# A change to a kernel

A Trainium2 kernel in Tile. Each change is traced through the code before it is run; then its result is given, and at the end why.

## The inputs

From the reference program:

~~~python
kernel_name = 'mk_adj_preln_d2_adj_256_8f8e17'
def setup_inputs(seed: int = 0):
    np.random.seed(seed)
    _w = jnp.asarray
    def _rec_inputs():
        import jax
        import jax.numpy as jnp
        _gk = jax.random.key(seed)
        x = -0.0005207 + 1.001 * jax.random.normal(jax.random.fold_in(_gk, 1), (8, 2048, 256), jnp.float32)
        _w = (1.0 + jnp.arange(2048, dtype=jnp.float32)) ** -0.5
        _w = _w / _w.mean()
        _pij = jnp.clip(0.0078125 * _w[:, None] * _w[None, :], 0.0, 1.0)
        _a = jax.random.uniform(jax.random.fold_in(_gk, 2), (2048, 2048)) < _pij
        adj = _a.astype(jnp.int32)
        return x, adj
    x, adj = _rec_inputs()
    def _L0_gnn_setup():
        import jax, jax.numpy as jnp
        import numpy as np
        import math
        CHUNK = 256
        NUM_HEADS = 4
        EPS = 1e-05
        key = jax.random.key(seed)
        ks = jax.random.split(key, 12)
        B, N, F = (4, 2048, 256)
        x = jax.random.normal(ks[0], (B, N, F), dtype=jnp.float32)
        adj_matrix = jax.random.randint(ks[1], (N, N), 0, 2, dtype=jnp.int32)
        s = 1.0 / math.sqrt(F)
        Wq = jax.random.normal(ks[2], (F, F), dtype=jnp.float32) * s
        bq = jnp.zeros((F,), dtype=jnp.float32)
        Wk = jax.random.normal(ks[3], (F, F), dtype=jnp.float32) * s
        bk = jnp.zeros((F,), dtype=jnp.float32)
        Wv = jax.random.normal(ks[4], (F, F), dtype=jnp.float32) * s
        bv = jnp.zeros((F,), dtype=jnp.float32)
        Wo = jax.random.normal(ks[5], (F, F), dtype=jnp.float32) * s
        bo = jnp.zeros((F,), dtype=jnp.float32)
        gamma = jnp.ones((F,), dtype=jnp.float32)
        beta = jnp.zeros((F,), dtype=jnp.float32)
        return {'x': x, 'adj_matrix': adj_matrix, 'Wq': Wq, 'bq': bq, 'Wk': Wk, 'bk': bk, 'Wv': Wv, 'bv': bv, 'Wo': Wo, 'bo': bo, 'gamma': gamma, 'beta': beta}
    _L0_gnn_all = _L0_gnn_setup()
    _L0_gnn_in = {k: v for k, v in _L0_gnn_all.items() if k in ('Wq', 'bq', 'Wk', 'bk', 'Wv', 'bv', 'Wo', 'bo', 'gamma', 'beta', )}
    del _L0_gnn_all
    def _L1_gnn_setup():
        import jax, jax.numpy as jnp
        import numpy as np
        IN_F = 256
        OUT_F = 256
        ALPHA = 0.01
        NEG_INF = -1000000000.0
        key = jax.random.key(seed)
        k_inp, k_adj, k_W, k_a = jax.random.split(key, 4)
        inp = jax.random.normal(k_inp, (8, 2048, IN_F), dtype=jnp.float32)
        adj = jax.random.randint(k_adj, (2048, 2048), 0, 2, dtype=jnp.int32)
        gain = 1.414
        lim_W = gain * np.sqrt(6.0 / (IN_F + OUT_F))
        W = jax.random.uniform(k_W, (IN_F, OUT_F), minval=-lim_W, maxval=lim_W, dtype=jnp.float32)
        lim_a = gain * np.sqrt(6.0 / (2 * OUT_F + 1))
        a = jax.random.uniform(k_a, (2 * OUT_F, 1), minval=-lim_a, maxval=lim_a, dtype=jnp.float32)
        return {'inp': inp, 'adj': adj, 'W': W, 'a': a}
    _L1_gnn_all = _L1_gnn_setup()
    _L1_gnn_in = {k: v for k, v in _L1_gnn_all.items() if k in ('W', 'a', )}
    del _L1_gnn_all
    return {
        "x": x,
        "adj": adj,
        "L0_gnn_Wq": _L0_gnn_in["Wq"],
        "L0_gnn_bq": _L0_gnn_in["bq"],
        "L0_gnn_Wk": _L0_gnn_in["Wk"],
        "L0_gnn_bk": _L0_gnn_in["bk"],
        "L0_gnn_Wv": _L0_gnn_in["Wv"],
        "L0_gnn_bv": _L0_gnn_in["bv"],
        "L0_gnn_Wo": _L0_gnn_in["Wo"],
        "L0_gnn_bo": _L0_gnn_in["bo"],
        "L0_gnn_gamma": _L0_gnn_in["gamma"],
        "L0_gnn_beta": _L0_gnn_in["beta"],
        "L1_gnn_W": _L1_gnn_in["W"],
        "L1_gnn_a": _L1_gnn_in["a"],
    }
~~~

## The kernel

This version passes the check below. Parts that the changes do not touch are left out, as marked.

~~~python
from contextlib import ExitStack
import concourse.bass as bass
import concourse.tile as tile
from concourse import mybir
from concourse.masks import make_identity
from concourse._compat import with_exitstack
F32 = mybir.dt.float32
BF16 = mybir.dt.bfloat16
I32 = mybir.dt.int32
I8 = mybir.dt.int8
AF = mybir.ActivationFunctionType
ALU = mybir.AluOpType
AX = mybir.AxisListType
PSUM = bass.MemoryType.PSUM
P = 128
EPS = 1e-5
HEADS = 4
CHUNK = 256
CLIP = 10.0
# ... lines 20 to 22 left out
def gnn_two_layers(
# ... lines 24 to 38 left out
    a1: bass.AP,
    out: bass.AP,
):
    nc = tc.nc
# ... lines 43 to 48 stand in the diff
    TB = NB // P
    NNB = N // NB
    NCH = N // CHUNK
    KT = CHUNK // P
    SC = float(DH) ** 0.5
    assert F == 256 and DH == 64 and N % NB == 0 and KT == 2
    const = ctx.enter_context(tc.tile_pool(name="const", bufs=1))
    xpool = ctx.enter_context(tc.tile_pool(name="xpool", bufs=2))
    small = ctx.enter_context(tc.tile_pool(name="small", bufs=4))
    ps = ctx.enter_context(tc.tile_pool(name="ps", bufs=2, space=PSUM))
    def ps_s():
        return ps.tile([P, 2, 512], F32, tag="s", name="ps_s")
    def ps_n():
        return ps.tile([P, 512], F32, tag="n", name="ps_n")
    def ps_t():
        return ps.tile([P, 512], F32, tag="t", name="ps_t")
    turn_about = [False, 0]
# ... lines 66 to 72 left out
    def ps_h():
# ... lines 74 to 76 left out
        return halves.pop(0)
    nc.scalar.preload_act_table_set("natural_log_exp_and_others")
    work = ctx.enter_context(tc.tile_pool(name="work", bufs=2, reuse_waits="tile"))
    ident = const.tile([P, P], F32, name="ident")
# ... lines 81 to 98 stand in the diff
    nc.gpsimd.memset(g[:, :, F:F + 1], 1.0)
    def row(src):
        return bass.AP(tensor=src.tensor, offset=src.offset, ap=[[0, P], [1, F]])
# ... lines 102 to 109 left out
    def load_x(b, nb, tag, bufs):
        t = xpool.tile([P, TB, F], F32, tag=tag, name=tag, bufs=bufs)
        nc.sync.dma_start(t, x[b, nb * NB:(nb + 1) * NB, :].rearrange("(t p) f -> p t f", p=P))
        return t
# ... lines 114 to 124 stand in the diff
        for di in range(FC):
            for do in range(FC):
                k = di * FC + do
                nc.tensor.transpose(pt[:, k * P:(k + 1) * P], raw[:, do, di * P:(di + 1) * P], ident)
        nc.vector.tensor_copy(wT.rearrange("p c f -> p (c f)"), pt)
    HALF = N // 2
    def load_rows(t, half):
        rows = xpool.tile([P, HALF], I32, tag="x", name="rows", bufs=NNB)
# ... lines 133 to 140 left out
    def turn_missing(z):
        pt = ps.tile([P, 8, P], BF16, tag="t", name="ps_z")
# ... lines 143 to 145 left out
    def keep_bounds(pt, t, half):
        nc.scalar.activation(
            bounds[t // TB][:, half * 8:(half + 1) * 8, (t % TB) * P:(t % TB + 1) * P], pt, AF.Copy,
            scale=-2.0 * CLIP * SC, bias=CLIP * SC,
        )
# ... lines 151 to 159 stand in the diff
            got[i] = missing_of(got[i], *parts[i])
# ... lines 161 to 175 stand in the diff
            stats = small.tile([P, 6], F32, tag="stats", name="stats")
# ... lines 177 to 185 stand in the diff
        )
    def norm_tiles(tag, bufs):
        mv = small.tile([P, TB, 2], F32, tag="mv", name="mv")
        rn = small.tile([P, 2, TB], F32, tag=tag, name=tag, bufs=bufs)
# ... lines 190 to 198 left out
    def transposed(hns, c):
        pt = ps_m()
        for t in range(TB):
            nc.tensor.transpose(pt[:, t * P:(t + 1) * P], hns[t // 2][:, t % 2, c * P:(c + 1) * P], ident)
        return pt
    class Projection:
        def __init__(self, b):
            self.b = b
            self.q = self.k = self.v = None
            self.x, self.mv, self.rn, self.hns, self.hT = {}, {}, {}, {}, {}
        def load(self, nb):
            self.x[nb] = load_x(self.b, nb, "xp", 2)
        def stats(self, nb, tiles):
# ... lines 212 to 231 stand in the diff
        def qk(self, nb, part=None, bank=ps_m):
            cols = slice(nb * NB, (nb + 1) * NB)
            for i, (w, b_c, dst) in enumerate(((wqT, bq_c, self.q), (wkT, bk_c, self.k))):
                for do in range(FC) if part in (None, i) else ():
# ... lines 236 to 242 left out
        def values(self, nb):
            if self.v is None:
                self.v = work.tile([P, NT, F], F32, tag="v", name="v", bufs=1)
            for t2 in range(TB // 2):
# ... lines 247 to 254 left out
                t0 = nb * TB + 2 * t2
# ... lines 256 to 260 left out
    def fence(before, after):
        nop = nc.sync.nop()
        for x in before:
            tc.add_manual_dep(nop.ins, x.ins.name, SYNC, reason="both write one bank of PSUM")
# ... lines 265 to 391 stand in the diff
            self.hn0, self.pp, self.hns = {}, {}, []
        def load(self):
            self.x4 = load_x(self.proj.b, self.nb, "x", NNB)
        def residual(self, t2):
            self.hn0[t2] = normed(self.x4, self.proj.rn[self.nb], t2)
        def output(self, t2):
            ctxT = self.attention.ctxT[self.nb]
# ... lines 399 to 406 left out
        def take(self, t2):
            if t2 == 0:
                self.o4 = work.tile([P, TB, F], F32, tag="o4", name="o4", bufs=1)
                self.mv, self.rn = norm_tiles("rn", 4)
            nc.vector.tensor_tensor(
                self.o4[:, 2 * t2:2 * t2 + 2, :], self.pp[t2].rearrange("p (i f) -> p i f", i=2),
                self.hn0[t2], op=ALU.add,
            )
        def bias(self, t2):
            hn = self.hn0[t2]
# ... lines 417 to 428 stand in the diff
                )
        def gamma(self):
            nc.vector.tensor_tensor(
                self.o4, self.o4, gamma_r[:, None, :].to_broadcast([P, TB, F]), op=ALU.mult
            )
        def beta(self):
# ... lines 435 to 437 left out
        def add(self):
            nc.vector.tensor_tensor(self.x4, self.x4, self.o4, op=ALU.add)
        def stats1(self, tiles):
# ... lines 441 to 448 stand in the diff
            self.hns.append(normed(self.x4, self.rn1, t2))
        def turn1(self, c):
            self.pt = transposed(self.hns, c)
        def keep1(self, c):
            if c == 0:
                self.hT = work.tile([P, FC, NB], F32, tag="hT", name="hT")
            nc.scalar.activation(
                self.hT[:, c, :], self.pt, AF.Copy, accum_out=self.sums[:, self.nb, c:c + 1]
            )
        def values(self, t):
            pp = self.pp[t] = ps_m()
            for di in range(FC):
                nc.tensor.matmul(
                    pp[:, 0:F + 2], self.hT[:, di, t * P:(t + 1) * P], w1s[:, di, :],
                    start=di == 0, stop=di == FC - 1,
                )
        def keep(self, t):
            pp = self.pp[t]
            at = self.nb * TB + t
# ... lines 468 to 497 stand in the diff
            self.b, self.blocks, self.sd, self.sums = b, blocks, sd, sums
            self.src = {}
            self.cd = small.tile([P, 2, NT], F32, tag="cd", name="cd", bufs=2)
# ... lines 501 to 509 left out
        def total(self):
            hsum = self.hsum = small.tile([P, FC], F32, tag="hsum", name="hsum", bufs=1)
            nc.vector.tensor_reduce(hsum, self.sums.rearrange("p n c -> p c n"), AX.X, ALU.add)
        def targets(self, t0=0, t1=NT):
            d = self.sd[:, 1, t0:t1]
            nc.scalar.activation(self.cd[:, 0, t0:t1], d, AF.Exp)
            nc.scalar.activation(self.cd[:, 1, t0:t1], d, AF.Exp, scale=SLOPE, bias=negshift)
        def sources(self, nb):
            pt = ps_m() if nb < 2 or nb % 2 else ps_s()[:, 0, :]
            for i in range(TB):
                t = TB * nb + i
                nc.tensor.transpose(
                    pt[:, i * P:(i + 1) * P], self.sd[:, 0, t:t + 1].to_broadcast([P, P]), ident
                )
# ... lines 524 to 530 stand in the diff
                    w[:, i, :], self.src[nb], self.cd[:, 0, j:j + 1], self.cd[:, 1, j:j + 1],
                    op0=ALU.mult, op1=ALU.max,
                )
# ... lines 534 to 540 stand in the diff
            if nb % 2 == 0:
                return [a[:, i, :] for a in (ps_s(), ps_s()) for i in range(2)]
            return [ps_n(), ps_t(), ps_n(), ps_t()]
        def products(self, accs, w, j4):
# ... lines 545 to 553 left out
        def finish(self, nb, accs, store=False):
            x4 = self.blocks[nb].x4
            for t in range(TB):
# ... lines 557 to 566 left out
                if store:
                    at = (nb * TB + t) * P
                    nc.sync.dma_start(out[self.b, at:at + P, :], x4[:, t, :])
        def store(self, nb):
            nc.sync.dma_start(
                out[self.b, nb * NB:(nb + 1) * NB, :].rearrange("(t p) f -> p t f", p=P), self.blocks[nb].x4
            )
# ... lines 574 to 580 stand in the diff
    proj.load(0)
    for name, w in (("q", wq), ("k", wk), ("v", wv)):
        raws[name] = load_weight(w)
    bq_c = column(bq, "bq_c")
    bk_c = column(bk, "bk_c")
    bv_r = row_bcast(bv, "bv_r")
    proj.load(1)
# ... lines 588 to 593 stand in the diff
    proj.norm(0, 0)
    proj.norm(0, 1)
    proj.turn(0, 0)
    proj.turn(0, 1)
    proj.tiles()
    bo_r = row_bcast(bo, "bo_r")
# ... lines 600 to 606 stand in the diff
            keep_bounds(turn_missing(found.pop(i)), *nearest[i])
            if i + 4 < len(nearest):
                rows[i + 4] = load_rows(*nearest[i + 4])
        if nb + 1 < NNB:
            proj.norm(nb + 1, 0)
        proj.qk(nb, bank=ps_h)
        if nb + 1 < NNB:
            proj.norm(nb + 1, 1)
            for i in (2 * nb + 2, 2 * nb + 3):
                found[i] = missing_of(rows.pop(i), *nearest[i])
            if nb + 2 < NNB:
                proj.load(nb + 2)
            proj.turn(nb + 1, 0)
# ... lines 620 to 625 stand in the diff
        nc.sync.dma_start(w1s[:, :, 0:F], w1.rearrange("(c p) f -> p c f", p=P))
    def layer1_vector(i):
        a_r = work.tile([P, F], F32, tag="r", name="a_r")
        nc.sync.dma_start(a_r, row(a1[i * F:(i + 1) * F, 0]))
        prod = hn_tile("prod")
        for c in range(FC):
            nc.vector.scalar_tensor_tensor(
                prod[:, c, :], w1s[:, c, 0:F], 1.0, a_r, op0=ALU.mult, op1=ALU.mult,
# ... lines 634 to 663 stand in the diff
                at((nb + 1) * PER + n, *pieces)
# ... lines 665 to 727 stand in the diff
        last.take(1)
        if ahead:
# ... lines 730 to 761 stand in the diff
        last.keep1(1)
# ... lines 763 to 770 stand in the diff
        one.total()
        if ahead:
            ahead.qk(3, 0)
            one.targets()
            one.sources(0)
            one.sources(1)
            ahead.qk(3, 1)
            ws[0] = one.weights(0, 0)
# ... lines 779 to 793 stand in the diff
                one.sources(nb + 1)
# ... lines 795 to 808 stand in the diff
    "x", "adj", "L0_gnn_Wq", "L0_gnn_bq", "L0_gnn_Wk", "L0_gnn_bk", "L0_gnn_Wv", "L0_gnn_bv",
    "L0_gnn_Wo", "L0_gnn_bo", "L0_gnn_gamma", "L0_gnn_beta", "L1_gnn_W", "L1_gnn_a",
]
def kernel(**inputs):
# ... lines 813 to 819 left out
    for name in _INS:
        a = _np.ascontiguousarray(inputs[name])
        arrays[f"in_{name}_dram"] = a
        args.append(nc.dram_tensor(f"in_{name}_dram", a.shape, _mybir.dt.from_np(a.dtype), kind="ExternalInput").ap())
    shape = tuple(arrays["in_x_dram"].shape)
    args.append(nc.dram_tensor("out_0_dram", shape, F32, kind="ExternalOutput").ap())
# ... lines 826 to 829 left out
~~~

## The check

Each version is built for the chip and then run in the instruction-level simulator with its race detector on. The run must end, and the outputs must be finite and agree with the reference within bounds. A version can fail by a data race, a semaphore race, a deadlock, NaN or inf, wrong values, a read of memory that it has not written, or a refusal by the build. The simulator fills memory that was never written with NaN and refuses most reads of bytes that still belong to an earlier tile. Tile gives a tile its slot at its first write; tiles of one tag take their slots in the order in which the code first writes them, while other ready work may be reordered; a deadlock over slots is found when the kernel is built.

## Change 1, to the kernel above

~~~diff
--- before.py
+++ after.py
@@ -43,6 +43,7 @@
     B, N, F = x.shape
     FC = F // P
     DH = F // HEADS
+    Q = P // 4
     NP = HEADS // 2
     NT = N // P
     NB = 512
@@ -81,18 +82,28 @@
     make_identity(nc, ident)
     ident_b = const.tile([P, P], BF16, name="ident_b")
     nc.vector.tensor_copy(ident_b, ident)
-    neghalf = const.tile([P, TB], F32, name="neghalf")
-    nc.gpsimd.memset(neghalf, -0.5)
+    eps = const.tile([P, 1], F32, name="eps")
+    nc.gpsimd.memset(eps, EPS)
     negshift = const.tile([P, 1], F32, name="negshift")
     nc.gpsimd.memset(negshift, -SHIFT)
-    ones = const.tile([P, DH], F32, name="ones")
+    ones = const.tile([P, Q], F32, name="ones")
     nc.gpsimd.memset(ones, 1.0)
     wqT = const.tile([P, FC, F], F32, name="wqT")
     wkT = const.tile([P, FC, F], F32, name="wkT")
     wvT = const.tile([P, FC, F], F32, name="wvT")
     woT = const.tile([P, FC, F], F32, name="woT")
     w1s = const.tile([P, FC, F + 2], F32, name="w1s")
-    bounds = [const.tile([P, NT, NB], I8, name=f"bound{nb}") for nb in range(NNB)]
+    kept = ctx.enter_context(tc.tile_pool(name="kept", bufs=1, space=bass.MemoryType.DRAM))
+    bound_d = [kept.tile([P, NT, NB], I8, name=f"bound_d{nb}") for nb in range(NNB)]
+    bounds, bounds1 = {}, {}
+    def bound_tile():
+        return xpool.tile([P, NT, NB], I8, tag="bound", name="bound", bufs=2)
+    def fetch_bounds(nb):
+        t = bound_tile()
+        nc.sync.dma_start(t, bound_d[nb])
+        return t
+    def store_bounds(nb):
+        nc.sync.dma_start(bound_d[nb], bounds[nb])
     lone = const.tile([P, NT], F32, name="lone")
     missing = const.tile([P, NT, 2], F32, name="missing")
     g = const.tile([P, NT, F + 1], F32, name="g")
@@ -114,11 +125,23 @@
     def hn_tile(name="hn"):
         return work.tile([P, 2, F], F32, tag="hn", name=name, bufs=5)
     def first(piece):
-        piece.first = True
+        piece.kind = "first"
+        return piece
+    def pe(piece):
+        piece.kind = "pe"
         return piece
     def load_weight(w):
         raw = hn_tile("raw")
         nc.sync.dma_start(raw, w.rearrange("(c p) f -> p c f", p=P))
+        return raw
+    def load_output_weight(w):
+        raw = hn_tile("raw")
+        for c in range(FC):
+            of_heads = w[c * P:(c + 1) * P, :].rearrange("p (h k d) -> p h k d", h=HEADS, k=2)
+            for k in range(2):
+                nc.sync.dma_start(
+                    raw[:, c, k * P:(k + 1) * P].rearrange("p (h d) -> p h d", h=HEADS), of_heads[:, :, k, :]
+                )
         return raw
     def turn_weight(raw, wT):
         pt = ps_m()
@@ -151,9 +174,9 @@
     def find_lone():
         nc.vector.tensor_reduce(lone, missing, AX.X, ALU.add)
         nc.vector.tensor_scalar(lone, lone, float(N), None, op0=ALU.is_equal)
-    def adjacency(t0):
+    def adjacency(nb):
         got = {}
-        parts = [(t0 + i, half) for i in range(TB) for half in range(2)]
+        parts = [(nb * TB + i, half) for i in range(TB) for half in range(2)]
         def load(i):
             got[i] = load_rows(*parts[i])
         def find(i):
@@ -161,15 +184,18 @@
         def turn(i):
             got[i] = turn_missing(got[i])
         def keep(i):
+            if i == 0:
+                bounds[nb] = bound_tile()
             keep_bounds(got.pop(i), *parts[i])
-        loads = [-6, -5, -4, 0, 1, 5, 5, 10]
-        finds = [-2, -1, 0, 4, 5, 9, 9, 12]
-        turns = [0, 1, 2, 5, 7, 10, 11, 13]
+        loads = [-2, -1, 3, 4, 6, 8, 10, 12]
+        turns = [3, 4, 6, 8, 10, 12, 14, 15]
         todo = {}
-        for i, (l, f, t) in enumerate(zip(loads, finds, turns)):
-            for at, piece in ((l, load), (f, find), (t, turn)):
-                todo.setdefault(at, []).append(lambda piece=piece, i=i: piece(i))
+        for i, (l, t) in enumerate(zip(loads, turns)):
+            todo.setdefault(l, []).append(lambda i=i: load(i))
+            todo.setdefault(t - 1, []).append(lambda i=i: find(i))
+            todo.setdefault(t, []).append(pe(lambda i=i: turn(i)))
             todo.setdefault(t + 1, []).append(first(lambda i=i: keep(i)))
+        todo.setdefault(17, []).append(lambda: store_bounds(nb))
         return todo
     def norm_stats(t4, mv, tiles):
         for t in tiles:
@@ -177,9 +203,8 @@
             nc.vector.bn_stats(stats, t4[:, t, :])
             nc.vector.bn_aggr(mv[:, t, :], stats)
     def norm_power(mv, rn):
-        ve = small.tile([P, TB], F32, tag="ve", name="ve", bufs=2)
-        nc.vector.tensor_scalar_add(ve, mv[:, :, 1], EPS)
-        nc.gpsimd.tensor_tensor(rn[:, 0, :], ve, neghalf, op=ALU.pow)
+        nc.scalar.activation(rn[:, 0, :], mv[:, :, 1], AF.Ln, bias=eps)
+        nc.scalar.activation(rn[:, 0, :], rn[:, 0, :], AF.Exp, scale=-0.5)
     def norm_shift(mv, rn):
         nc.vector.scalar_tensor_tensor(
             rn[:, 1, :], mv[:, :, 0], -1.0, rn[:, 0, :], op0=ALU.mult, op1=ALU.mult
@@ -212,20 +237,24 @@
             if tiles[0] == 0:
                 self.mv[nb], self.rn[nb] = norm_tiles("krn", 2 * NNB)
             norm_stats(self.x[nb], self.mv[nb], tiles)
-            if tiles[-1] == TB - 1:
-                norm_power(self.mv[nb], self.rn[nb])
+        def power(self, nb):
+            norm_power(self.mv[nb], self.rn[nb])
         def shift(self, nb):
             norm_shift(self.mv[nb], self.rn[nb])
         def norm(self, nb, t2):
             self.hns.setdefault(nb, []).append(normed(self.x[nb], self.rn[nb], t2))
         def turn(self, nb, c):
+            self.put(nb, c)
+            self.take(nb, c)
+        def put(self, nb, c):
             if c == 0:
                 self.hT[nb] = work.tile([P, FC, NB], F32, tag="hT", name="hT")
-            pt = transposed(self.hns[nb], c)
+            self.pt = transposed(self.hns[nb], c)
+        def take(self, nb, c):
             if c == 0:
-                nc.vector.tensor_copy(self.hT[nb][:, 0, :], pt)
+                nc.vector.tensor_copy(self.hT[nb][:, 0, :], self.pt)
             else:
-                nc.scalar.activation(self.hT[nb][:, 1, :], pt, AF.Copy)
+                nc.scalar.activation(self.hT[nb][:, 1, :], self.pt, AF.Copy)
         def tiles(self):
             self.q = [work.tile([P, N], F32, tag=f"q{i}", name=f"q{i}", bufs=1) for i in range(NP)]
             self.k = [work.tile([P, N], F32, tag=f"k{i}", name=f"k{i}", bufs=1) for i in range(NP)]
@@ -265,127 +294,155 @@
         for x in after:
             tc.add_manual_dep(x.ins, nop.ins.name, SYNC, reason="both write one bank of PSUM")
     class Attention:
-        STEPS = [(nb, p, j) for nb in range(NNB) for p in range(NP) for j in range(NCH)]
+        STEPS = [(nb, j) for nb in range(NNB) for j in range(NCH)]
+        ORDER = [(0, 1), (0, 0), (1, 1), (1, 0)]
         def __init__(self, proj):
             self.q, self.k, self.v = proj.q, proj.k, proj.v
-            self.s, self.e, self.both, self.num, self.total, self.rz, self.ctxT = ({} for _ in range(7))
-        def logits(self, n, i, kt):
-            nb, p, j = self.STEPS[n]
+            self.before, self.rest = {}, ()
+            self.s, self.e, self.both, self.num, self.total, self.rz, self.prod, self.ctxT = ({} for _ in range(8))
+        def logits(self, n, o, kt):
+            nb, j = self.STEPS[n]
+            p, i = self.ORDER[o]
             rows = slice(i * DH, (i + 1) * DH)
-            for c in range(2):
-                at = (j * KT + kt) * P + c * DH
+            if kt == 0:
+                self.s[n, o] = ps_s()
+            for c in range(4):
+                at = (j * KT + kt) * P + c * Q
                 nc.tensor.matmul(
-                    self.s[n][i][c * DH:(c + 1) * DH, kt, :], self.k[p][rows, at:at + DH],
+                    self.s[n, o][c * Q:(c + 1) * Q, kt, :], self.k[p][rows, at:at + Q],
                     self.q[p][rows, nb * NB:(nb + 1) * NB], start=True, stop=True,
                 )
-        def values(self, n, half, kt, start=False, stop=False):
-            nb, p, j = self.STEPS[n]
+        def values(self, n, half, c, kt):
+            nb, j = self.STEPS[n]
             rows = slice(half * DH, (half + 1) * DH)
+            started = (n, c) in self.num
+            if not started:
+                self.num[n, c] = ps_n()
             made = []
-            for i in range(2):
-                h = 2 * p + i
+            for h in range(HEADS):
+                p, i = divmod(h, 2)
+                at = h * DH + c * Q
                 made.append(nc.tensor.matmul(
-                    self.num[n][i * DH:(i + 1) * DH, :], self.v[rows, j * KT + kt, h * DH:(h + 1) * DH],
-                    self.e[n][rows, i * KT + kt, :], start=start, stop=stop,
+                    self.num[n, c][h * Q:(h + 1) * Q, :], self.v[rows, j * KT + kt, at:at + Q],
+                    self.e[n, p][rows, i * KT + kt, :],
+                    start=not started, stop=half == (1 if c else 0) and kt == KT - 1,
                 ))
             return made
-        def sums(self, n, half, start=False, stop=False):
+        def sums(self, n, half):
             rows = slice(half * DH, (half + 1) * DH)
+            if half:
+                self.total[n] = ps_t()
             return [
                 nc.tensor.matmul(
-                    self.total[n][i * DH:(i + 1) * DH, :], ones[rows, :], self.both[n][rows, i, :],
-                    start=start, stop=stop,
-                )
-                for i in range(2)
+                    self.total[n][h * Q:(h + 1) * Q, :], ones[rows, :], self.both[n, h // 2][rows, h % 2, :],
+                    start=half == 1, stop=half == 0,
+                )
+                for h in range(HEADS)
             ]
-        def products(self, n, m):
-            if n is not None:
-                self.s[n] = [ps_s() for _ in range(2)]
-            if m is not None:
-                self.num[m] = ps_n()
-            if n is not None and m is not None:
-                self.logits(n, 0, 0)
-                self.values(m, 1, 0, start=True)
-                self.logits(n, 0, 1)
-                upper = self.values(m, 1, 1)
-                self.total[m] = ps_t()
-                lower_sums = self.sums(m, 0, start=True)
-                self.logits(n, 1, 0)
-                lower = self.values(m, 0, 0)
-                self.logits(n, 1, 1)
-                self.values(m, 0, 1, stop=True)
-                upper_sums = self.sums(m, 1, stop=True)
-                fence(upper, lower)
-                fence(lower_sums, upper_sums)
-            elif n is not None:
-                for kt in range(KT):
-                    for i in range(2):
-                        self.logits(n, i, kt)
-            elif m is not None:
-                nb, p, j = self.STEPS[m]
-                for kt in range(KT):
-                    for i in range(2):
-                        h = 2 * p + i
-                        nc.tensor.matmul(
-                            self.num[m][i * DH:(i + 1) * DH, :],
-                            self.v[:, j * KT + kt, h * DH:(h + 1) * DH], self.e[m][:, i * KT + kt, :],
-                            start=kt == 0, stop=kt == KT - 1,
-                        )
-                self.total[m] = ps_t()
-                for i in range(2):
-                    nc.tensor.matmul(
-                        self.total[m][i * DH:(i + 1) * DH, :], ones, self.both[m][:, i, :],
-                        start=True, stop=True,
-                    )
-        def exponentials(self, n, i):
-            nb, p, j = self.STEPS[n]
-            if i == 0:
-                self.e[n] = work.tile([P, 2 * KT, NB], F32, tag="e", name="e", bufs=3)
-            e = self.e[n][:, i * KT:(i + 1) * KT, :]
+        def clip(self, n, o):
+            nb, j = self.STEPS[n]
+            p, i = self.ORDER[o]
+            if (n, p) not in self.e:
+                self.e[n, p] = work.tile([P, 2 * KT, NB], F32, tag="e", name="e", bufs=5)
             nc.vector.scalar_tensor_tensor(
-                e, self.s[n][i], -CLIP * SC, bounds[nb][:, j * KT:(j + 1) * KT, :], op0=ALU.max, op1=ALU.min
+                self.e[n, p][:, i * KT:(i + 1) * KT, :], self.s.pop((n, o)), -CLIP * SC,
+                bounds[nb][:, j * KT:(j + 1) * KT, :], op0=ALU.max, op1=ALU.min,
             )
+        def exponentials(self, n, o):
+            p, i = self.ORDER[o]
+            e = self.e[n, p][:, i * KT:(i + 1) * KT, :]
             nc.scalar.activation(e, e, AF.Exp, scale=1.0 / SC)
-        def add(self, n):
-            self.both[n] = work.tile([P, 2, NB], F32, tag="both", name="both")
-            e = self.e[n].rearrange("p (i k) q -> p k i q", k=KT)
-            nc.gpsimd.tensor_tensor(self.both[n], e[:, 0], e[:, 1], op=ALU.add)
+        def add(self, n, p):
+            self.both[n, p] = work.tile([P, 2, NB], F32, tag="both", name="both")
+            e = self.e[n, p].rearrange("p (i k) q -> p k i q", k=KT)
+            nc.gpsimd.tensor_tensor(self.both[n, p], e[:, 0], e[:, 1], op=ALU.add)
         def invert(self, n):
-            rz = self.rz[n] = work.tile([P, NB], F32, tag="rz", name="rz", bufs=3)
+            rz = self.rz[n] = work.tile([P, NB], F32, tag="rz", name="rz", bufs=1)
             nc.scalar.activation(rz, self.total.pop(n), AF.Ln)
             nc.scalar.activation(rz, rz, AF.Exp, scale=-1.0)
-            del self.e[n], self.both[n]
-        def scale(self, n):
-            nb, p, j = self.STEPS[n]
-            num, rz = self.num.pop(n), self.rz[n]
-            if (p, j) == (0, 0):
-                self.ctxT[nb] = work.tile([P, NP, NB], F32, tag="ctx", name="ctxT")
-            dst = self.ctxT[nb][:, p, :] if j == 0 else rz
-            nc.vector.tensor_tensor(dst, num, rz, op=ALU.mult)
+        def scale(self, n, c):
+            nb, j = self.STEPS[n]
+            if j == 0 and c == 0:
+                self.ctxT[nb] = work.tile([P, 2, NB], F32, tag="ctx", name="ctxT")
+            if j > 0 and c == 0:
+                self.prod[n] = work.tile([P, 2, NB], F32, tag="prod", name="prod", bufs=1)
+            dst = self.ctxT[nb] if j == 0 else self.prod[n]
+            nc.vector.tensor_tensor(dst[:, c, :], self.num.pop((n, c)), self.rz[n], op=ALU.mult)
         def gather(self, n):
-            nb, p, j = self.STEPS[n]
-            rz = self.rz.pop(n)
+            nb, j = self.STEPS[n]
             if j > 0:
-                dst = self.ctxT[nb][:, p, :]
-                nc.gpsimd.tensor_tensor(dst, dst, rz, op=ALU.add)
-        def period(self, n):
-            steps = len(self.STEPS)
-            front = n if n < steps else None
-            back = n - 2 if 0 <= n - 2 < steps else None
-            close = n - 3 if 0 <= n - 3 < steps else None
-            self.products(front, back)
-            if close is not None:
-                self.scale(close)
-            if front is not None:
-                self.exponentials(front, 0)
-            if 0 <= n - 1 < steps:
-                self.add(n - 1)
-            if back is not None:
-                self.invert(back)
-            if front is not None:
-                self.exponentials(front, 1)
-            if close is not None:
-                self.gather(close)
+                dst = self.ctxT[nb]
+                nc.gpsimd.tensor_tensor(dst, dst, self.prod.pop(n), op=ALU.add)
+        def has(self, n):
+            return 0 <= n < len(self.STEPS)
+        def begin(self, f, pieces=()):
+            self.run(pieces, "first")
+            if self.has(f - 3):
+                made = {}
+                for kt in range(KT):
+                    for half, c in ((0, 0), (1, 1)):
+                        made.setdefault(c, []).extend(self.values(f - 3, half, c, kt))
+                for c in range(2):
+                    fence(self.before.pop((f - 3, c)), made[c])
+            if self.has(f - 1):
+                self.clip(f - 1, 0)
+            if self.has(f - 3):
+                self.invert(f - 3)
+            if self.has(f - 2):
+                self.exponentials(f - 2, 3)
+            if self.has(f - 1):
+                self.exponentials(f - 1, 0)
+            self.run(pieces, "pe")
+            if self.has(f - 1):
+                for kt in range(KT):
+                    self.logits(f - 1, 1, kt)
+                    self.logits(f - 1, 2, kt)
+            if self.has(f - 3):
+                self.scale(f - 3, 0)
+                self.scale(f - 3, 1)
+            if self.has(f - 2):
+                self.add(f - 2, 1)
+            if self.has(f - 3):
+                self.gather(f - 3)
+            self.rest = pieces
+        def end(self, f, pieces=()):
+            if self.has(f - 1):
+                self.clip(f - 1, 1)
+                self.clip(f - 1, 2)
+            self.run(pieces, "first")
+            self.run(self.rest, None)
+            if self.has(f - 1):
+                self.exponentials(f - 1, 1)
+                self.exponentials(f - 1, 2)
+            if self.has(f - 2):
+                made = {}
+                for kt in range(KT):
+                    for half, c in ((0, 1), (1, 0)):
+                        made.setdefault(c, []).extend(self.values(f - 2, half, c, kt))
+                for c in range(2):
+                    self.before[f - 2, c] = made[c]
+            if self.has(f - 1):
+                self.logits(f - 1, 3, 0)
+            if self.has(f - 2):
+                sums = self.sums(f - 2, 1)
+            if self.has(f - 1):
+                self.logits(f - 1, 3, 1)
+            if self.has(f):
+                self.logits(f, 0, 0)
+            self.run(pieces, None)
+            self.run(pieces, "pe")
+            if self.has(f - 2):
+                fence(sums, self.sums(f - 2, 0))
+            if self.has(f):
+                self.logits(f, 0, 1)
+            if self.has(f - 1):
+                self.clip(f - 1, 3)
+                self.add(f - 1, 0)
+        @staticmethod
+        def run(pieces, kind):
+            for piece in pieces:
+                if getattr(piece, "kind", None) == kind:
+                    piece()
     class Between:
         def __init__(self, nb, proj, attention, sd, sums):
             self.nb, self.proj, self.attention, self.sd, self.sums = nb, proj, attention, sd, sums
@@ -417,12 +474,12 @@
             nc.vector.tensor_tensor(hn, hn, bo_r[:, None, :].to_broadcast([P, 2, F]), op=ALU.add)
         def stats(self, tiles):
             norm_stats(self.o4, self.mv, tiles)
-            if tiles[-1] == TB - 1:
-                norm_power(self.mv, self.rn)
+        def power(self):
+            norm_power(self.mv, self.rn)
         def shift(self):
             norm_shift(self.mv, self.rn)
-        def scaled(self):
-            for t in range(TB):
+        def scaled(self, tiles):
+            for t in tiles:
                 o = self.o4[:, t, :]
                 nc.scalar.activation(
                     o, o, AF.Identity, bias=self.rn[:, 1, t:t + 1], scale=self.rn[:, 0, t:t + 1]
@@ -441,8 +498,8 @@
             if tiles[0] == 0:
                 self.mv1, self.rn1 = norm_tiles("rn", 4)
             norm_stats(self.x4, self.mv1, tiles)
-            if tiles[-1] == TB - 1:
-                norm_power(self.mv1, self.rn1)
+        def power1(self):
+            norm_power(self.mv1, self.rn1)
         def shift1(self):
             norm_shift(self.mv1, self.rn1)
         def norm1(self, t2):
@@ -468,30 +525,40 @@
             nc.scalar.activation(g[:, at, 0:F], pp[:, 0:F], AF.Copy)
             nc.vector.tensor_copy(self.sd[:, :, at], pp[:, F:F + 2])
         def beside(self):
-            v = [17, 18, 19, 20] if self.nb == NNB - 2 else [17, 18, 21, 22]
             todo = {
                 -1: [self.load],
                 1: [lambda: self.residual(0)],
-                2: [lambda: self.bias(0), lambda: self.residual(1)],
-                3: [lambda: self.output(0), lambda: self.bias(1)],
-                4: [first(lambda: self.take(0)), lambda: self.output(1)],
-                5: [first(lambda: self.take(1))],
-                6: [lambda: self.stats(range(0, 2))],
-                7: [lambda: self.stats(range(2, 4))],
-                8: [self.shift, self.scaled, self.beta],
-                9: [self.gamma],
-                10: [self.add],
-                11: [lambda: self.stats1(range(0, 2))],
-                12: [lambda: self.stats1(range(2, 4))],
-                13: [self.shift1, lambda: self.norm1(0)],
-                14: [lambda: self.norm1(1)],
-                15: [lambda: self.turn1(0)],
-                16: [first(lambda: self.keep1(0)), lambda: self.turn1(1)],
-                17: [first(lambda: self.keep1(1))],
+                2: [lambda: self.residual(1)],
+                3: [lambda: self.bias(0)],
+                4: [lambda: self.bias(1)],
+                5: [self.beta],
+                6: [pe(lambda: self.output(0))],
+                7: [first(lambda: self.take(0)), pe(lambda: self.output(1))],
+                8: [first(lambda: self.take(1))],
+                9: [lambda: self.stats(range(0, 2))],
+                10: [lambda: self.stats(range(2, 4))],
+                11: [self.power],
+                12: [self.shift],
+                13: [lambda: self.scaled(range(0, 2))],
+                14: [lambda: self.scaled(range(2, 4))],
+                15: [self.gamma],
+                16: [self.add],
+                17: [lambda: self.stats1(range(0, 2))],
+                18: [lambda: self.stats1(range(2, 4))],
+                19: [self.power1],
+                20: [self.shift1],
             }
-            for t in range(TB):
-                todo.setdefault(v[t], []).append(lambda t=t: self.values(t))
-                todo.setdefault(v[t] + 1, []).append(first(lambda t=t: self.keep(t)))
+            if self.nb < NNB - 2:
+                todo.update({
+                    21: [lambda: self.norm1(0)],
+                    22: [lambda: self.norm1(1)],
+                    24: [pe(lambda: self.turn1(0))],
+                    25: [first(lambda: self.keep1(0)), pe(lambda: self.turn1(1))],
+                    26: [first(lambda: self.keep1(1))],
+                })
+                for t in range(TB):
+                    todo.setdefault(26 + t, []).append(pe(lambda t=t: self.values(t)))
+                    todo.setdefault(27 + t, []).append(first(lambda t=t: self.keep(t)))
             return todo
     class Layer1:
         def __init__(self, b, blocks, sd, sums):
@@ -524,7 +591,7 @@
             self.src[nb] = work.tile([P, NB], F32, tag="hn", name="src", bufs=5)
             nc.scalar.activation(self.src[nb], pt, AF.Exp, scale=1.0 - SLOPE, bias=negshift)
         def weights(self, nb, j4):
-            w = work.tile([P, 4, NB], F32, tag="e", name="w", bufs=3)
+            w = work.tile([P, 4, NB], F32, tag="e", name="w", bufs=5)
             for i in range(4):
                 j = 4 * j4 + i
                 nc.vector.tensor_scalar(
@@ -534,7 +601,7 @@
                 if i % 2:
                     two = w[:, i - 1:i + 1, :]
                     nc.vector.scalar_tensor_tensor(
-                        two, bounds[nb][:, j - 1:j + 1, :], 0.0, two, op0=ALU.is_gt, op1=ALU.mult
+                        two, bounds1[nb][:, j - 1:j + 1, :], 0.0, two, op0=ALU.is_gt, op1=ALU.mult
                     )
             return w
         def accumulators(self, nb):
@@ -574,7 +641,9 @@
     E = mybir.EngineType
     ctx.enter_context(tc.manual_schedule(engines={E.PE, E.DVE, E.Activation, E.Pool, E.SP}))
     STEPS = len(Attention.STEPS)
-    PER = STEPS // NNB
+    STEPS2 = 2 * STEPS
+    HALVES = STEPS2 + 6
+    PER = STEPS2 // NNB
     proj = Projection(0)
     turn_about[0] = True
     raws = {}
@@ -588,6 +657,7 @@
     nearest = [(t, half) for t in range(TB) for half in range(2)]
     rows = {i: load_rows(*nearest[i]) for i in range(4)}
     proj.stats(0, range(TB))
+    proj.power(0)
     for name, wT in (("q", wqT), ("k", wkT), ("v", wvT)):
         turn_weight(raws[name], wT)
     proj.shift(0)
@@ -600,7 +670,9 @@
     gamma_r = row_bcast(gamma, "gamma_r")
     beta_r = row_bcast(beta, "beta_r")
     found = {i: missing_of(rows.pop(i), *nearest[i]) for i in range(2)}
+    bounds[0] = bound_tile()
     proj.stats(1, range(TB))
+    proj.power(1)
     proj.shift(1)
     for nb in range(NNB):
         for i in (2 * nb, 2 * nb + 1):
@@ -620,6 +692,7 @@
             proj.turn(nb + 1, 1)
             if nb + 2 < NNB:
                 proj.stats(nb + 2, range(TB))
+                proj.power(nb + 2)
                 proj.shift(nb + 2)
         proj.values(nb)
     def layer1_weight():
@@ -634,30 +707,41 @@
                 accum_out=w1s[:, c, F + i:F + i + 1],
             )
     once = {
-        1: [lambda: raws.update(o=load_weight(wo)), layer1_weight],
-        4: [lambda: turn_weight(raws["o"], woT)],
-        5: [lambda: layer1_vector(0)],
-        6: [lambda: layer1_vector(1)],
-        NNB * PER - PER: [find_lone],
+        1: [lambda: raws.update(o=load_output_weight(wo)), layer1_weight],
+        2: [lambda: store_bounds(0)],
+        5: [pe(lambda: turn_weight(raws["o"], woT))],
+        6: [lambda: layer1_vector(0)],
+        7: [lambda: layer1_vector(1)],
+        HALVES - PER: [find_lone],
     }
     for nb in range(1, NNB):
-        for at, pieces in sorted(adjacency(nb * TB).items()):
-            once.setdefault(max((nb - 1) * PER + at, 0), []).extend(pieces)
+        for n, pieces in sorted(adjacency(nb).items()):
+            once.setdefault(max((nb - 1) * PER + n, 0), []).extend(pieces)
     for piece in once.pop(0):
         piece()
     stored = []
+    projs = {0: proj, 1: Projection(1)}
     att = Attention(proj)
-    att.period(0)
-    att.period(1)
+    att.begin(0)
+    att.end(0)
+    att.begin(1)
+    att.end(1)
     for b in range(B):
         sd = small.tile([P, 2, NT], F32, tag="sd", name="sd", bufs=2)
         sums = small.tile([P, NNB, FC], F32, tag="sums", name="sums", bufs=2)
-        blocks = [Between(nb, proj, att, sd, sums) for nb in range(NNB)]
-        last = blocks[NNB - 1]
-        ahead = Projection(b + 1) if b + 1 < B else None
+        blocks = [Between(nb, projs[b], att, sd, sums) for nb in range(NNB)]
+        mid, last = blocks[NNB - 2:]
+        ahead = projs.get(b + 1)
+        one = Layer1(b, blocks, sd, sums)
+        pieces1 = [(nb, j4) for nb in range(NNB) for j4 in range(NT // 4)]
+        ws, accs = {}, {}
         todo = {}
         def at(n, *pieces):
             todo.setdefault(n, []).extend(pieces)
+        def early(i):
+            one.products(accs[0], ws.pop(i), i)
+        def fetch(of, nb):
+            of[nb] = fetch_bounds(nb)
         at(5, *stored)
         for nb in range(NNB - 1):
             for n, pieces in blocks[nb].beside().items():
@@ -665,63 +749,69 @@
         if b == 0:
             for n, pieces in once.items():
                 at(n, *pieces)
-        at(STEPS - 8, last.load)
-        at(STEPS - 5, lambda: last.residual(0))
-        at(STEPS - 4, lambda: last.residual(1), lambda: last.bias(0))
-        at(STEPS - 3, lambda: last.bias(1))
-        at(STEPS, last.beta)
-        if ahead:
             for nb in range(NNB):
-                start = 2 + PER * nb - (nb > 0)
-                if nb == 0:
-                    ahead.load(0)
-                else:
-                    at(start - 8, lambda nb=nb: ahead.load(nb))
-                at(start, lambda nb=nb: ahead.stats(nb, range(0, 2)))
-                at(start + 1, lambda nb=nb: ahead.stats(nb, range(2, 4)))
-                at(start + 2, lambda nb=nb: ahead.shift(nb))
-            at(STEPS - 13, lambda: ahead.load(0))
-            at(STEPS - 12, lambda: ahead.load(1))
-            at(STEPS - 9, lambda: ahead.norm(0, 0))
-            at(STEPS - 8, lambda: ahead.norm(0, 1))
-            at(STEPS - 7, lambda: ahead.turn(0, 0))
-            at(STEPS - 6, lambda: ahead.turn(0, 1))
-            at(STEPS, ahead.tiles, lambda: ahead.qk(0, bank=ps_h), lambda: ahead.norm(1, 0))
-            at(STEPS + 1, lambda: ahead.norm(1, 1))
+                n = PER * nb + 10
+                at(n - 5, lambda nb=nb: ahead.load(nb))
+                at(n, lambda nb=nb: ahead.stats(nb, range(0, 2)))
+                at(n + 1, lambda nb=nb: ahead.stats(nb, range(2, 4)))
+                at(n + 2, lambda nb=nb: ahead.power(nb))
+                at(n + 3, lambda nb=nb: ahead.shift(nb))
+        else:
+            at(5, lambda: fetch(bounds, 1))
+            at(PER + 3, lambda: fetch(bounds, 2))
+            at(2 * PER + 3, lambda: fetch(bounds, 3))
+        at(3 * PER + 3, lambda: fetch(bounds1, 0))
+        at(STEPS2 + 2, lambda: fetch(bounds1, 1))
+        at(STEPS2 - 8, last.load)
+        at(STEPS2 - 5, lambda: last.residual(0))
+        at(STEPS2 - 4, lambda: last.residual(1))
+        at(STEPS2 - 3, lambda: last.bias(0))
+        at(STEPS2 - 2, lambda: last.bias(1))
+        at(STEPS2 + 3, last.beta)
+        if ahead:
+            at(STEPS2 - 14, lambda: ahead.load(0))
+            at(STEPS2 - 13, lambda: ahead.load(1))
+            at(STEPS2 - 11, lambda: ahead.norm(0, 0))
+            at(STEPS2 - 10, lambda: ahead.norm(0, 1))
+            at(STEPS2 - 2, pe(lambda: ahead.put(0, 0)))
+            at(STEPS2 - 1, first(lambda: ahead.take(0, 0)), pe(lambda: ahead.put(0, 1)))
+            at(STEPS2, first(lambda: ahead.take(0, 1)))
+            at(STEPS2 + 2, pe(lambda: ahead.tiles()), pe(lambda: ahead.qk(0, 0, ps_h)), lambda: ahead.norm(1, 0))
+            at(STEPS2 + 3, pe(lambda: ahead.qk(0, 1, ps_h)), lambda: ahead.norm(1, 1))
+        else:
+            at(STEPS2 + 1, lambda: one.targets(0, 2 * TB))
+            at(STEPS2 + 2, pe(lambda: one.sources(0)))
+            def begin1():
+                accs[0] = one.accumulators(0)
+                ws[0] = one.weights(0, 0)
+                early(0)
+            at(STEPS2 + 3, pe(begin1))
         turn_about[0] = False
         for n in sorted(todo):
-            if n < 2:
+            if n < 4:
                 for piece in todo.pop(n):
                     piece()
-        for n in range(2, STEPS + 2):
-            pieces = todo.pop(n, [])
-            for piece in pieces:
-                if hasattr(piece, "first"):
-                    piece()
-            att.period(n)
-            for piece in pieces:
-                if not hasattr(piece, "first"):
-                    piece()
-        turn_about[0] = True
-        att.period(STEPS + 2)
-        for n in sorted(todo):
-            for piece in todo[n]:
-                piece()
-        one = Layer1(b, blocks, sd, sums)
-        pieces = [(nb, j4) for nb in range(NNB) for j4 in range(NT // 4)]
-        ws, accs = {}, {}
-        def early(i):
-            one.products(accs[0], ws.pop(i), i)
+        for f in range(2, STEPS + 3):
+            if f == STEPS + 2:
+                turn_about[0] = True
+            att.begin(f, todo.pop(2 * f, []))
+            att.end(f, todo.pop(2 * f + 1, []))
+        assert not todo
         if ahead:
             ahead.load(2)
             ahead.turn(1, 0)
             ahead.turn(1, 1)
+        mid.norm1(0)
+        mid.norm1(1)
+        if ahead:
             ahead.values(0)
         else:
-            one.targets(0, NT - TB)
-            one.sources(0)
-            accs[0] = one.accumulators(0)
-            ws[0] = one.weights(0, 0)
+            ws[1] = one.weights(0, 1)
+            early(1)
+        mid.turn1(0)
+        mid.keep1(0)
+        mid.turn1(1)
+        mid.keep1(1)
         last.output(0)
         last.output(1)
         last.take(0)
@@ -730,32 +820,37 @@
             ahead.norm(2, 0)
             ahead.norm(2, 1)
             ahead.load(3)
+        for t in range(TB):
+            mid.values(t)
+            mid.keep(t)
+        if ahead:
             ahead.qk(1)
+        else:
+            one.targets(2 * TB, 3 * TB)
+            ws[2] = one.weights(0, 2)
         last.stats(range(TB))
+        last.power()
         last.shift()
-        last.scaled()
+        last.scaled(range(TB))
         if ahead:
             ahead.turn(2, 0)
             ahead.turn(2, 1)
             ahead.values(1)
-        else:
-            early(0)
-            ws[1] = one.weights(0, 1)
         last.gamma()
         last.add()
         last.stats1(range(TB))
+        last.power1()
         last.shift1()
         if ahead:
             ahead.norm(3, 0)
             ahead.norm(3, 1)
             ahead.qk(2)
-        else:
-            early(1)
-            ws[2] = one.weights(0, 2)
         last.norm1(0)
         last.norm1(1)
         if ahead:
             ahead.values(2)
+        else:
+            early(2)
         last.turn1(0)
         last.keep1(0)
         last.turn1(1)
@@ -763,8 +858,6 @@
         if ahead:
             ahead.turn(3, 0)
             ahead.turn(3, 1)
-        else:
-            early(2)
         for t in range(TB):
             last.values(t)
             last.keep(t)
@@ -779,15 +872,16 @@
             one.mean()
             ahead.values(3)
         else:
-            one.targets(NT - TB, NT)
+            one.targets(3 * TB, NT)
             one.sources(1)
             ws[3] = one.weights(0, 3)
             one.mean()
-        for i, (nb, j4) in enumerate(pieces):
+        far = projs[b + 2] = Projection(b + 2) if b + 2 < B else None
+        for i, (nb, j4) in enumerate(pieces1):
             if not ahead and i < 3:
                 continue
-            if i + 1 < len(pieces):
-                ws[i + 1] = one.weights(*pieces[i + 1])
+            if i + 1 < len(pieces1):
+                ws[i + 1] = one.weights(*pieces1[i + 1])
             if nb not in accs:
                 accs[nb] = one.accumulators(nb)
             if j4 == 1 and nb + 1 < NNB and nb + 1 not in one.src:
@@ -795,14 +889,27 @@
             one.products(accs[nb], ws.pop(i), j4)
             if j4 == 0 and nb > 0:
                 one.finish(nb - 1, accs[nb - 1])
+            if j4 == 0 and nb > 0 and nb + 1 < NNB:
+                fetch(bounds1, nb + 1)
+            if ahead and (nb, j4) == (NNB - 1, 0):
+                fetch(bounds, 0)
             if j4 == 1 and nb > 0:
                 one.store(nb - 1)
-            if ahead and i == len(pieces) - 3:
-                proj = ahead
-                att = Attention(proj)
-                att.period(0)
-            if ahead and i == len(pieces) - 2:
-                att.period(1)
+            if far and j4 == 1:
+                far.load(nb)
+            if far and j4 == 2:
+                far.stats(nb, range(TB))
+                far.power(nb)
+            if far and j4 == 3:
+                far.shift(nb)
+            if ahead and i == len(pieces1) - 3:
+                att = Attention(ahead)
+                att.begin(0)
+                att.end(0)
+            if ahead and i == len(pieces1) - 2:
+                att.begin(1)
+        if ahead:
+            att.end(1)
         one.finish(NNB - 1, accs[NNB - 1], store=not ahead)
         stored = [lambda one=one: one.store(NNB - 1)]
 _INS = [
~~~

### Trace

1. Hunks in diff order.
- `Q = P // 4` = 32; `eps` replaces `neghalf`; `ones` shrinks to [P, 32].
- `bounds` leaves const: four DRAM tiles `bound_d`, SBUF tag "bound" with bufs=2, and `fetch_bounds`/`store_bounds` on sync.
- `first`/`pe` set `kind`; `load_output_weight` permutes columns of `wo`.
- `adjacency(nb)` gets new load/find/turn/keep times and a store at 17.
- `norm_power` becomes Ln, then Exp; `power` is split from `stats`; `turn` becomes `put`/`take`.
- `Attention` is rewritten: steps (nb, j), `begin`/`end` halves, tags s, n, t, "e" (5), "both" (2), "rz" (1), "prod" (1), and new fences.
- `Between.beside` is retimed; Layer1 reads `bounds1`.
- The main schedule has new times for loads on tags "x", "xp" and "bound", and for the last blocks.

2. Constants. NB=512, NNB=4, NCH=8, so STEPS=32, STEPS2=64, PER=16. `begin(f)` takes key 2f and `end(f)` takes key 2f+1. Plain pieces of an even key run in `end(f)` through `self.rest`. The largest key is 48+20=68, and f runs to 34, so `assert not todo` holds.

3. SBUF space. A bounds tile is 16*512*1 = 8 KiB: 32 KiB becomes 16. "e" grows from 3 to 5 tiles of 8 KiB (+16), "prod" adds 4, "rz" drops from 6 to 2 KiB (-4). The net is near zero, so growth is no concern.

4. Output weight. `num[n, c]` partition h*32+q holds v column h*64+c*32+q. `raw[:, c, k*P:(k+1)*P]` viewed as (h d) receives w column h*64+k*32+d. These agree with the `ctxT` chunks.

5. Zero regions. Each `start=True` matmul of `values` and `sums` writes 32 partitions, exactly one quadrant h. The Trainium skill gives the cleared region as the whole bank on the written quadrants, so heads do not clear one another. `started` is false only for the first `kt` of each c. Does accumulation mix row tiles in one bank? c=1 gets half 0 in `end`, then half 1 in the next `begin`; c=0 the opposite. `fence(self.before.pop((f - 3, c)), made[c])` orders the two sets. For the totals, `fence(sums, self.sums(f - 2, 0))` does it.

6. PSUM slots. s: `s[n,0]` is made in `end(n)` and clipped in `begin(n+1)` before `logits(n,1)` and `(n,2)`; both of those are clipped before `logits(n,3)` and `logits(n+1,0)`. Two slots suffice. n: the two `num` tiles are scaled in `begin`, before the next pair. t, at key 22: `output(0)` and a turn take both slots after `invert`; at key 23 the "first" pieces read both before the new total.

7. "e": live are e[n], e[n+1] and e[n+2,0], which is 5. `values(n)` is emitted in `begin(n+3)`, and `e[n+2,1]` follows in `end(n+3)`. "both": `sums(n,0)` stands before `add(n+1,0)` in `end(n+2)`. Both counts fit.

8. Tag "bound", bufs=2, for b=0. bounds[2] is first kept at 20; bounds[0] was last clipped at 17 and stored at 2. bounds[3] from 36; bounds[1] last at 33. `bounds1[0]` at 51; bounds[2] last at 49. `bounds1[1]` at 66; bounds[3] last at 65. In Layer1, `fetch(bounds1, nb + 1)` follows `weights(nb-1, 3)`. No tile is asked for ahead of its predecessor's last read.

9. Tag "x", 4 slots. By key 31, x4[0] and x4[1] hold two. Rows of `adjacency(3)` load at 30, 31, 35, 36, 38, 40, 42, 44 and are found at 34, 35, 37, 39, 41, 43, 45, 46, so at most two are live at each load. At 47 x4[2] finds a slot free.

10. Tag "xp", 2 slots (`load_x(self.b, nb, "xp", 2)`), b=0. The new loop uses n = PER*nb+10 and loads at n-5: keys 5, 21, 37, 53. Their stats are at 10/11, 26/27, 42/43, 58/59. The other set is `at(STEPS2 - 14, lambda: ahead.load(0))` = 50 and `STEPS2 - 13` = 51 for load(1), with norm(0,0) at 53, norm(0,1) at 54, norm(1,0) at 66, norm(1,1) at 67. In key order: load(0)@50 and load(1)@51 take both slots (x[2] was finished at 43), then load(3)@53. Does a slot exist at 53? x[0] still has its read `normed(self.x[nb], self.rn[nb], t2)` for t2=1 at key 54; x[1] has reads at 66 and 67. Both slots are held, so load(3) must wait for norm(0,1).

11. Is that wait only a delay? Key 53 runs in `end(26)` and key 54 runs as `rest` in `end(27)`. `tc.manual_schedule` names PE, DVE, Activation, Pool and SP, so each keeps written order. load(3) is `nc.sync.dma_start`; later in `end(26)` the fence makes `nop = nc.sync.nop()` behind it on SP. Its `after` side is `sums(24, 0)`, so PE stops there until the nop runs.

12. Can any engine reach norm(0,1) in `end(27)`?
- ACT: `begin(27)` emits `invert(24)`, which reads total(24), unfinished without `sums(24, 0)`. ACT stops.
- DVE: `clip(26, 0)` may pass, but `scale(24, 0)` needs `rz` from `invert(24)`. DVE stops.
- Pool: `add(25, 1)` in `begin(27)` needs `exponentials(25, 3)`, behind `invert(24)` on ACT. Pool stops. (`gather(24)` emits nothing, since j=0.)
- PE waits for SP, and SP waits for the slot.
The body of `normed` is left out, but every compute engine is stopped ahead of it, so its engine does not matter. The circle is load(3) → norm(0,1) → invert(24) → sums(24,0) → nop → load(3).

13. Does b=0 really have both sets? `projs = {0: proj, 1: Projection(1)}` and x has B=8, so `ahead` exists and both blocks register. For b≥1 the early loads come from `far.load` in Layer1, so the clash is confined to b=0.

14. Weighing. Softmax layout, zero regions, fences and the bound rotation hold in the printed lines. The "xp" request at key 53, with two live tiles ahead of it and a fence nop behind it on SP, forms a cycle that does not depend on timing. The forecast is a deadlock over slots, found when the kernel is built, ahead of any run-time fault.

Verdict before the run: it deadlocks (chance of passing: 4 in 100).

### Result

The version deadlocked.

~~~text
DeadlockException: Deadlock detected!
Tile xp_3714 (needed by I-3715, InstDMACopy from kernel.py::123) is waiting for a slot of tag 'xp' (without tag= or offset=, a tile's tag is its name) of pool 'xpool' (bufs=2); all of that tag's slots are held by xp_3557, xp_3603.
Tile both_3729 (needed by I-3730, InstTensorTensor from kernel.py::358) is waiting for a slot of tag 'both' (without tag= or offset=, a tile's tag is its name) of pool 'work' (bufs=2); all of that tag's slots are held by both_3615, both_3663.
If the tiles on a line above must be live at the same time, raise bufs= for their tag or give some of them another tag.
  line 933, in kernel: with _tile.TileContext(nc) as tc:
~~~

## Trying a fix

Step 10 found it: xp_3714 is the key 53 `load(3)`; xp_3557 and xp_3603 are the loads at 50 and 51. both_3729 follows, likely `add(25, 0)` behind `sums(24, 0)`. The statistics' two reads of x[3] must precede key 51, so the four statistics loads move earlier.

~~~diff
--- before.py
+++ after.py
@@ -751,5 +751,5 @@
                 at(n, *pieces)
             for nb in range(NNB):
-                n = PER * nb + 10
+                n = PER * nb + 1
                 at(n - 5, lambda nb=nb: ahead.load(nb))
                 at(n, lambda nb=nb: ahead.stats(nb, range(0, 2)))
~~~

Loads move to -4, 12, 28 and 44, and their statistics end at 2, 18, 34 and 50. The load at 50 takes x[2]'s slot and the load at 51 takes x[3]'s, both already read. The first block's load and statistics now run before the loop; tag "krn" still needs eight slots. Tag "hn" reaches its five at key 54, after `take(0)`. A later fault, hidden by this build error, is the main risk. Chance of passing: 82 in 100.

The patched version passed the check.

The run confirms that the key clash was the only fault the check finds; with the one changed line the waits can end, so the patch cures the fault. It was not run on a chip.

"must precede key 51" is false: pieces at 51 registered before `load(1)` would serve, as would, by the printed keys, moving the load at 51 past the norm at 54: the load at 53 would then take x[2]'s slot. The patch gives up spreading the first block's load and statistics among the attention steps of the loop.

## Why change 1 failed

In a manual schedule that names its engine, a load that waits for a slot holds up everything written after it on that engine until the last read of that slot's earlier tile. If that read is written after the load and depends on anything behind the load on that queue, the waits close a circle. This rests on the code and the message, with no skill page needed.

Before the change, the last statistics load stood at key 41 and its statistics at 49 and 50, ahead of the reloads at 51 and 52.

On a chip. The build stops while the instructions are being ordered, so no program exists and nothing reaches a chip.

The trace in hindsight. The forecast was right and the cause is the real one. Steps 10 to 12 decided it: two live 'xp' tiles at key 53, and the nop behind the load on SP.

Step 12 has one false sentence and one stop placed too late. "`clip(26, 0)` may pass" is false: it needs `logits(26, 0, 1)`, written after `sums(24, 0)` on PE, so DVE never reaches past it. "Pool: `add(25, 1)` in `begin(27)` needs `exponentials(25, 3)`" states a true need, but Pool stops earlier, at `add(25, 0)` in `end(26)`. The circle closes all the same; only the stop that it passes through depends on the engine of `normed`.

Step 12 needs nothing from the left-out body of `normed`, since every compute engine has stopped ahead of it. The deadlock settles that the two sets of loads clash; the fences and zero regions were put to the check only in the patched version, which passed, and no run tested them alone.

To carry over. When loads of one tag are given new times in a manual schedule, merge every set of keys that uses the tag and check that each load has a slot whose last read is written earlier. Where one has not, see what stands behind the load on its queue, nops of fences included, and whether that last read depends on any of it.
